# A change to a kernel

A Trainium2 kernel in raw Bass. Each change is traced through the code before it is run; then its result is given, and at the end why.

## The inputs

From the reference program:

~~~python
kernel_name = 'mk_seq_preln_d1_jaxref_r8_4eab13'
_drawn_inputs = setup_inputs
def setup_inputs(seed: int=0):
    np.random.seed(seed)
    _w = jnp.asarray
    def _L0_attn_setup():
        import jax, jax.numpy as jnp
        import numpy as np
        EMBED_DIM = 128
        BLOCK_SIZE = 256
        key = jax.random.key(seed)
        kx, kk, kq, kv = jax.random.split(key, 4)
        s = 1.0 / np.sqrt(EMBED_DIM)
        x = jax.random.normal(kx, (4, BLOCK_SIZE, EMBED_DIM), dtype=jnp.float32)
        Wk = jax.random.uniform(kk, (EMBED_DIM, EMBED_DIM), jnp.float32, -s, s)
        Wq = jax.random.uniform(kq, (EMBED_DIM, EMBED_DIM), jnp.float32, -s, s)
        Wv = jax.random.uniform(kv, (EMBED_DIM, EMBED_DIM), jnp.float32, -s, s)
        return {'x': x, 'Wk': Wk, 'Wq': Wq, 'Wv': Wv}
    _L0_attn_in = _L0_attn_setup()
    def _L0_ffn_setup():
        import jax, jax.numpy as jnp
        import numpy as np
        B, S, DIM = (2, 256, 128)
        HID = 256
        E, NSH, TOPK = (8, 2, 2)
        def _ffn(x, w1, w2, w3):
            return jax.nn.silu(x @ w1.T) * (x @ w3.T) @ w2.T
        key = jax.random.key(seed)
        ks = jax.random.split(key, 8)
        sc = 0.02
        return {'x': jax.random.normal(ks[0], (B, S, DIM), jnp.float32), 'router_w': jax.random.normal(ks[1], (E, DIM), jnp.float32) * sc, 'expert_bias': jnp.zeros((E,), jnp.float32), 'w1': jax.random.normal(ks[2], (E, HID, DIM), jnp.float32) * sc, 'w3': jax.random.normal(ks[3], (E, HID, DIM), jnp.float32) * sc, 'w2': jax.random.normal(ks[4], (E, DIM, HID), jnp.float32) * sc, 'sw1': jax.random.normal(ks[5], (NSH, HID, DIM), jnp.float32) * sc, 'sw3': jax.random.normal(ks[6], (NSH, HID, DIM), jnp.float32) * sc, 'sw2': jax.random.normal(ks[7], (NSH, DIM, HID), jnp.float32) * sc}
    _L0_ffn_in = _L0_ffn_setup()
    _d = {'L0_attn_x': _L0_attn_in['x'], 'L0_attn_Wk': _L0_attn_in['Wk'], 'L0_attn_Wq': _L0_attn_in['Wq'], 'L0_attn_Wv': _L0_attn_in['Wv'], 'L0_ffn_router_w': _L0_ffn_in['router_w'], 'L0_ffn_expert_bias': _L0_ffn_in['expert_bias'], 'L0_ffn_w1': _L0_ffn_in['w1'], 'L0_ffn_w3': _L0_ffn_in['w3'], 'L0_ffn_w2': _L0_ffn_in['w2'], 'L0_ffn_sw1': _L0_ffn_in['sw1'], 'L0_ffn_sw3': _L0_ffn_in['sw3'], 'L0_ffn_sw2': _L0_ffn_in['sw2']}
    _x0 = _d['L0_attn_x']
    _d['L0_attn_x'] = jax.random.normal(jax.random.fold_in(jax.random.key(seed), 1), (4, 1024, 128), dtype=_x0.dtype)
    del _x0
    return _d
def setup_inputs(seed=0):
    import zlib
    import numpy as np
    out = dict(_drawn_inputs(seed))
    spreads = {'L0_ffn_expert_bias': (0.0, 0.8)}
    factors = {'L0_ffn_router_w': 8.0,
     'L0_ffn_w1': 8.0,
     'L0_ffn_w3': 8.0,
     'L0_ffn_w2': 8.0,
     'L0_ffn_sw1': 4.847,
     'L0_ffn_sw3': 4.826,
     'L0_ffn_sw2': 4.836}
    for name, (base, spread) in spreads.items():
        noise = np.random.default_rng([zlib.crc32(name.encode()), seed]).standard_normal(out[name].shape)
        drawn = base * np.exp(spread * noise) if base else spread * noise
        out[name] = jnp.asarray(drawn.astype(out[name].dtype))
    for name, factor in factors.items():
        out[name] = (out[name] * factor).astype(out[name].dtype)
    return out
~~~

## The kernel

This version passes the check below. Parts that the changes do not touch are left out, as marked.

~~~python
from contextlib import ExitStack
import concourse.bass as bass
from concourse import mybir
F32 = mybir.dt.float32
F32R = mybir.dt.float32r
BF16 = mybir.dt.bfloat16
I32 = mybir.dt.int32
U32 = mybir.dt.uint32
ALU = mybir.AluOpType
ACT = mybir.ActivationFunctionType
AXX = mybir.AxisListType.X
P = 128
CREDIT = 3
EPS = 1e-5
MASKED = -3.0e38
def done(n):
    return n + 1 + CREDIT
class Chain:
    def __init__(self, eng, sem, per):
        self.eng, self.sem, self.per = eng, sem, per
    def start(self, n):
        self.base, self.k = CREDIT + n * self.per, 0
    def inc(self, ins):
        self.k += 1
        ins.then_inc(self.sem, 1)
    def link(self, ins):
        self.inc(ins)
        self.wait()
    def wait(self):
        self.eng.wait_ge(self.sem, self.base + self.k)
    def end(self):
        self.wait()
        assert self.k == self.per, self.k
def build(nc, x, wk, wq, wv, router_w, expert_bias, w1, w3, w2, sw1, sw3, sw2, out, xbuf, ybuf):
    B, T, C = x.shape
    E, HID, _ = w1.shape
    NSH = sw1.shape[0]
    NX = NSH + E
    NTOK = B * T
    NT = NTOK // P
    TB = T // P
    KTOP = 2
    REGION = NTOK + P
    ROW = C + 2
    SLOTS = 4 * -(-((KTOP * NTOK + E * (P - 1)) // P) // 4)
    PAIRS = SLOTS // 2
    SPARE = SLOTS - KTOP * NTOK // P
    GT = 4
    NG = NT // GT
    WCOLS = 2 * HID + HID // P * C
    WBLK = WCOLS // P
    SCALE = float(C) ** -0.5
# ... lines 53 to 55 left out
    with ExitStack() as ctx:
        def sb(name, shape, dt=F32):
            return ctx.enter_context(nc.sbuf_tensor(name, shape, dt))
        def sem(name):
            return ctx.enter_context(nc.semaphore(name))
        x_all = sb("x_all", [P, NT, C])
        w_parts = sb("w_parts", [P, NX, WBLK, 2, P], F32R)
        raw = [sb(f"raw{n}", [P, WBLK, P]) for n in range(2)]
        wqkv = sb("wqkv", [P, 3, C])
        rw_raw = sb("rw_raw", [P, C])
        bias_col = sb("bias_col", [E, 1])
        SM = 3 * C
        sm_hi = sb("sm_hi", [P, SM], F32R)
        sm_lo = sb("sm_lo", [P, SM], F32R)
        ident = sb("ident", [P, P])
# ... lines 71 to 91 left out
        prob = [sb(f"prob{n}", [P, T]) for n in range(2)]
        pT_hi = [sb(f"pT_hi{n}", [P, T], F32R) for n in range(2)]
        pT_lo = [sb(f"pT_lo{n}", [P, T], F32R) for n in range(2)]
        nmax = sb("nmax", [P, TB])
        rsum = sb("rsum", [P, TB])
        rinv = sb("rinv", [P, TB])
# ... lines 98 to 125 left out
        hid = [sb(f"hid{n}", [P, 512]) for n in range(2)]
# ... lines 127 to 150 left out
        NC = 8
        CT = NT // NC
        RING = 4
# ... lines 154 to 157 left out
        PARTS = [(n, 0, CT) for n in range(NC - 1)] + [(NC - 1, 0, CT // 2), (NC - 1, CT // 2, CT)]
        PARTS = [(0, 0, CT // 2), (0, CT // 2, CT)] + PARTS[1:]
        NPART = len(PARTS)
        ps = ctx.enter_context(nc.psum_tensor("ps", [P, 8 * 512], F32))
        def bank(n, cols=512, first=0):
            return ps[:, n * 512 + first:n * 512 + first + cols]
        def tile_of(a, t):
            return a[:, bass.ds(t, 1), :].rearrange("p o c -> p (o c)")
        HBLK = WBLK // 2
        def routed_half(b, j, part):
            half = w_parts[:, :, j % 2 * HBLK:(j % 2 + 1) * HBLK, part, :]
            return half[:, bass.ds(NSH + 2 * b + j // 2, 1), :, :].rearrange("p o m c -> p (o m) c")
        def blocks(a):
            return a.rearrange("p (m c) -> p m c", c=P)
        ORDER = [n // 2 if n % 2 == 0 else TB - 1 - n // 2 for n in range(TB)]
        def chunks(k):
            i = ORDER[k]
            if k % 2 == 0:
                return [(1, 0, i + 1)]
            return [(4, 0, 4), (5, 4, i + 1)]
        FILL_BANK = (7, 1, 7, 1, 4, 5)
        CH = [sum(len(chunks(m)) for m in range(k)) for k in range(TB)]
        NCH = CH[-1] + len(chunks(TB - 1))
        def halves(a, k):
            return a.rearrange("p (s h) -> p s h", s=2)[:, :, k * HID:(k + 1) * HID]
        def alone(eng):
            eng.sem_inc(S["passed"], 1)
        s_x0 = sem("s_x0")
        s_x1 = sem("s_x1")
        s_small = sem("s_small")
        s_raw = [sem(f"s_raw{n}") for n in range(2)]
        s_pad0 = sem("s_pad0")
        s_rows = [sem(f"s_rows{n}") for n in range(2)]
        s_padw = sem("s_padw")
# ... lines 192 to 194 left out
        s_out = [sem(f"s_out{n}") for n in range(2)]
        S = {n: sem("s_" + n) for n in (
            "c_const c_norm2 c_yid c_st1 c_st2 c_agg c_n2 c_cnt c_rt1 c_rt2 c_tab c_tab2 c_fin passed "
            "zeroed const smT smhi smlo wT whi wlo wfT wfhi wflo "
            "st1 pow1 shift1 norm1 fill fhi flo score nmax prob pT pThi pTlo rinv pv x2 "
            "filled2 st2 pow2 shift2 "
            "norm2 row1 t2 t2hi t2lo lt lthi r3 rt1 rk rt2 tanh rows_sent gu silu mul hhi hlo yT yThi back addb "
            "padpos tabr tab tx xhi xlo emeta eh esilu emul eth ehhi ehlo ey ylo eyout ysent yall "
            "fin").split()}
        block = ctx.enter_context(nc.Block())
        def credit(eng, *which):
            for n in which:
                eng.sem_inc(S[n], CREDIT)
        @block.sync
        def _(sp):
            sp.dma_start(x_all[:, 0:TB, :], x_rows[:, 0:TB, :]).then_inc(s_x0, 16)
            for n, w in enumerate((wq, wk, wv)):
                sp.dma_start(wqkv[:, n, :], w).then_inc(s_small, 16)
            sp.wait_ge(S["zeroed"], 1)
            sp.dma_start(rw_raw[0:E, :], router_w).then_inc(s_small, 16)
            sp.dma_start(bias_col[:], expert_bias.rearrange("(e o) -> e o", o=1)).then_inc(s_small, 16)
            def load_expert(par, a1, a3, a2):
                for n, a in enumerate((a1, a3)):
                    sp.dma_start(raw[par][:, 2 * n:2 * n + 2, :],
                                 a.rearrange("o (j p) c -> p (o j) c", p=P)).then_inc(s_raw[par], 16)
                sp.dma_start(raw[par][:, 4:6, :].rearrange("p j c -> p (j c)"),
                             a2.rearrange("o p h -> p (o h)")).then_inc(s_raw[par], 16)
            for n in range(NSH):
                load_expert(n, sw1[n:n + 1], sw3[n:n + 1], sw2[n:n + 1])
            sp.dma_start(x_all[:, TB:NT, :], x_rows[:, TB:NT, :]).then_inc(s_x1, 16)
            with sp.Fori(0, B) as b:
                for k in range(2):
                    sp.wait_ge(S["wT"], done(k))
                    sp.wait_ge(S["wfT"], done(4 * b + 2 * k - 3))
                    e = bass.ds(2 * b + k, 1)
                    load_expert(k, w1[e, :, :], w3[e, :, :], w2[e, :, :])
            sp.wait_ge(S["const"], 1)
            for n in range(8):
                r = E * REGION + n * P
                sp.dma_start(xbuf[r:r + P, :], padrow[:]).then_inc(s_pad0, 16)
            sp.wait_ge(s_pad0, 8 * 16)
            sp.wait_ge(S["padpos"], 1)
            for e in range(E):
                r = sp.value_load(padpos[0:1, e:e + 1], min_val=0, max_val=E * REGION - P)
                sp.dma_start(xbuf[bass.ds(r, P), :], padrow[:]).then_inc(s_padw, 16)
            sp.wait_ge(S["tabr"], 1)
            first = [sp.value_load(slot_ri[0:1, q:q + 1], min_val=0, max_val=E * REGION + 7 * P) for q in range(4)]
            sp.wait_ge(s_padw, E * 16)
            for par in range(2):
                sp.wait_ge(s_rows[par], NG // 2 * GT * KTOP * 16)
            for q in range(4):
                sp.dma_start(xg[:, q, :], xbuf[bass.ds(first[q], P), :]).then_inc(s_xg[q], 16)
            def load_slots(i, off):
                p, par = 2 * i + off, off % 2
                sp.wait_ge(S["tx"], done(p - 2))
                sp.wait_ge(S["emeta"], done(p - 2))
                for k in range(2):
                    r = sp.value_load(slot_ri[0:1, bass.ds(2 * p + k, 1)], min_val=0, max_val=E * REGION + 7 * P)
                    q = 2 * par + k
                    sp.dma_start(xg[:, q, :], xbuf[bass.ds(r, P), :]).then_inc(s_xg[q], 16)
            with sp.Fori(0, PAIRS // 2 - 1) as i:
                load_slots(i, 2)
                load_slots(i, 3)
            sp.wait_ge(S["yall"], 1)
            for n in range(NC):
                if n >= RING:
                    sp.wait_ge(S["fin"], done(n - RING + 1))
                for k in range(KTOP):
                    src = ybuf[k * NTOK + n * CT * P:k * NTOK + (n + 1) * CT * P, :]
                    sp.dma_start(yb[k][n % RING], src.rearrange("(t p) c -> p t c", p=P)).then_inc(s_yb[k][n], 16)
            for h in range(2):
                sp.wait_ge(s_out[h], NPART // 2 * 16)
        @block.gpsimd
        def _(pl):
# ... lines 269 to 289 left out
            cc.wait()
            pl.nop().then_inc(S["const"], 1)
            def rstd_1():
                pl.tensor_tensor(rstd[:], veps[:], mhalf[:], ALU.pow).then_inc(S["pow1"], 1)
            def rstd_2(b):
                pl.wait_ge(S["st2"], done(b))
                alone(pl)
                bt = bass.ds(b * TB, TB)
                pl.tensor_tensor(rstd2_p[:, bt], veps2_p[:, bt], mhalf[:], ALU.pow).then_inc(S["pow2"], 1)
            pl.wait_ge(S["st1"], done(0))
            rstd_1()
            with pl.Fori(0, B - 1) as b:
                pl.wait_ge(S["st1"], done(b + 1))
                rstd_1()
                rstd_2(b)
            rstd_2(B - 1)
            rstd_2(B)
            c2 = Chain(pl, S["c_norm2"], KTOP)
            def row_names(i, off):
# ... lines 309 to 313 left out
            def send(i, off):
                g, par = 2 * i + off, off % 2
                pl.wait_ge(S["row1"], done(KTOP * g + 1))
                pl.wait_ge(S["rt2"], done(g))
                alone(pl)
# ... lines 319 to 364 left out
            pl.nop().then_inc(S["yall"], 1)
        @block.scalar
        def _(act):
            credit(act, "c_n2", "smhi", "whi", "wfhi", "fhi", "prob", "pThi", "norm2", "row1", "t2hi", "lthi", "tanh",
                   "silu", "hhi", "yThi", "xhi", "esilu", "ehhi", "ylo")
            def normalise(b, first, last):
                if first == 0:
                    act.wait_ge(S["shift1"], done(b - 1))
                    act.wait_ge(S["fill"], done(6 * b - 3))
                    alone(act)
                for t in range(first, last):
                    act.activation(xn[:, t, :], tile_of(x_all, b * TB + t), ACT.Identity,
                                   bias=shift[:, t:t + 1], scale=rstd[:, t:t + 1]).then_inc(S["norm1"], 1)
            for n, factor in enumerate((1.0, SCALE, 1.0)):
                act.wait_ge(S["smT"], done(0))
                act.activation(sm_hi[:, n * C:(n + 1) * C], bank(7, C, n * C), ACT.Copy, scale=factor).then_inc(S["smhi"], 1)
            for n in range(NSH):
                act.wait_ge(S["wT"], done(n))
                act.activation(w_parts[:, n, :, 0, :], blocks(bank(2 + 2 * n, WCOLS)), ACT.Copy).then_inc(S["whi"], 1)
            def wf_hi(b, j):
                act.wait_ge(S["wfT"], done(4 * b + j))
                alone(act)
                act.activation(routed_half(b, j, 0), blocks(bank(7, HBLK * P)), ACT.Copy).then_inc(S["wfhi"], 1)
            def fill_hi(b, f):
                act.wait_ge(S["fill"], done(6 * b + f))
                dst = (xT_hi, yT_hi, v_hi)[f // 2]
                if f < 4:
                    act.wait_ge(S["score"], done(TB * b - 1))
                else:
                    act.wait_ge(S["pv"], done(TB * b - 1))
                act.activation(dst[:, f % 2 * 512:f % 2 * 512 + 512], bank(FILL_BANK[f]), ACT.Copy).then_inc(S["fhi"], 1)
            def exp(b, k):
                i, n = ORDER[k], TB * b + k
                act.wait_ge(S["nmax"], done(n))
                act.wait_ge(S["pT"], done(NCH * b + (CH[k - 1] if k else 0) - 1))
                act.wait_ge(S["rinv"], done(n - 2))
                act.activation(prob[k % 2][:, 0:(i + 1) * P], bank(2 * (k % 2), (i + 1) * P), ACT.Exp,
                               bias=nmax[:, i:i + 1], accum_out=rsum[:, i:i + 1]).then_inc(S["prob"], 1)
            def pT_split(b, k, h):
                bk, j0, j1 = chunks(k)[h]
                act.wait_ge(S["pT"], done(NCH * b + CH[k] + h))
                act.wait_ge(S["pv"], done(TB * b + k - 2))
                act.activation(pT_hi[k % 2][:, j0 * P:j1 * P], bank(bk, (j1 - j0) * P), ACT.Copy).then_inc(S["pThi"], 1)
            c_n2 = Chain(act, S["c_n2"], GT)
            def normalise2(i, off, first=0, last=GT):
# ... lines 410 to 416 left out
                if last == GT:
                    c_n2.end()
                    act.nop().then_inc(S["norm2"], 1)
            def t2_hi(i, off, bk=6):
                g = 2 * i + off
                act.wait_ge(S["t2"], done(g))
                act.activation(x2T_hi[off % 2][:], bank(bk), ACT.Copy).then_inc(S["t2hi"], 1)
            def first_exps(b):
                exp(b, 0)
                fill_hi(b, 4)
                exp(b, 1)
                fill_hi(b, 5)
            def batch_act(b, more):
                pT_split(b, 0, 0)
                wf_hi(b, 0)
                for k in range(2, TB):
                    for h in range(len(chunks(k - 1))):
                        pT_split(b, k - 1, h)
                    if k <= 3:
                        wf_hi(b, k - 1)
                    exp(b, k)
                    if k == 4:
                        wf_hi(b, k - 1)
                    if more and 5 <= k <= 6:
                        normalise(b + 1, 4 * (k - 5), 4 * (k - 4))
                    if not more and k == 5:
                        act.wait_ge(S["shift2"], 1)
                        normalise2(0, 0)
                    if not more and k == 6:
                        normalise2(0, 1)
                if more:
                    fill_hi(b + 1, 0)
                else:
                    t2_hi(0, 0, 7)
                pT_split(b, TB - 1, 0)
                if more:
                    fill_hi(b + 1, 1)
                pT_split(b, TB - 1, 1)
                if more:
                    fill_hi(b + 1, 2)
                    fill_hi(b + 1, 3)
                    first_exps(b + 1)
            for f in range(4):
                fill_hi(0, f)
            first_exps(0)
            with act.Fori(0, B - 1) as b:
                batch_act(b, True)
            batch_act(B - 1, False)
            def rows(i, off):
                g, par = 2 * i + off, off % 2
                act.wait_ge(S["rows_sent"], done(g - 2))
                alone(act)
                for k in range(KTOP):
                    act.activation(xrow[k][par][:, :, 0:C], xn[:, par * GT:(par + 1) * GT, :], ACT.Copy).then_inc(S["row1"], 1)
            def lt_bias(i, off, bk=6):
                g = 2 * i + off
                act.wait_ge(S["lt"], done(g))
                act.wait_ge(S["r3"], done(g - 1))
                act.activation(logitT[:], bank(bk)[0:E, :], ACT.Identity, bias=bias_col[:]).then_inc(S["lthi"], 1)
            def unit_silu(g, u):
                n = 4 * g + u
                act.wait_ge(S["gu"], done(n))
                act.wait_ge(S["mul"], done(n - 2))
                act.activation(sil[u % 2][:], bank(2 * (u % 2)), ACT.Silu).then_inc(S["silu"], 1)
# ... lines 481 to 485 left out
            def weights(g):
                act.wait_ge(S["rt1"], done(g))
                act.activation(gapt[:], gap[:], ACT.Tanh, scale=0.5).then_inc(S["tanh"], 1)
# ... lines 489 to 555 left out
            def e_step(i, off, y1=True, h=True, x=True, y0=True, up=True):
                if y1:
                    y_small(i, off - 2, 1)
                if h:
                    h_hi(i, off)
                if x:
                    x_hi(i, off + 3)
                if y0:
                    y_small(i, off - 1, 0)
                if up:
                    e_silu(i, off + 2)
# ... lines 567 to 573 left out
            L = PAIRS // 2
# ... lines 575 to 587 left out
        @block.vector
        def _(ve):
            credit(ve, "c_st1", "c_st2", "c_agg", "c_cnt", "c_rt1", "c_rt2", "c_tab", "c_tab2", "c_fin")
            credit(ve, "smlo", "wlo", "wflo", "st1", "shift1", "norm1", "flo", "nmax", "pTlo", "rinv", "x2", "st2",
                   "t2lo", "rt1", "rt2", "mul", "hlo", "addb", "xlo", "emeta", "emul", "ehlo", "eyout", "fin")
            c1 = Chain(ve, S["c_st1"], 2 * TB)
            def stats1(b, first, last):
                if first == 0:
                    c1.start(b)
                for t in range(first, last):
                    c1.inc(ve.bn_stats(stats[:, t, :], tile_of(x_all, b * TB + t)))
            def aggr1(b):
# ... lines 600 to 603 left out
                c1.end()
                ve.tensor_scalar(veps[:], mv[:, :, 1], EPS, None, ALU.add).then_inc(S["st1"], 1)
            ve.memset(stats2[:], 1.0).then_inc(S["filled2"], 1)
            def shift_1(b):
                ve.wait_ge(S["pow1"], done(b))
                ve.scalar_tensor_tensor(out=shift[:], in0=mv[:, :, 0], scalar=-1.0, in1=rstd[:], op0=ALU.mult,
                                        op1=ALU.mult).then_inc(S["shift1"], 1)
            ve.wait_ge(s_x0, 16)
            stats1(0, 0, TB)
            aggr1(0)
            ve.wait_ge(S["smhi"], done(2))
            for n, factor in enumerate((1.0, SCALE, 1.0)):
                c = slice(n * C, (n + 1) * C)
                ve.scalar_tensor_tensor(out=sm_lo[:, c], in0=bank(7, C, n * C), scalar=factor, in1=sm_hi[:, c].bitcast(F32),
                                        op0=ALU.mult, op1=ALU.subtract).then_inc(S["smlo"], 1)
            ve.wait_ge(S["pow1"], done(0))
            for t in range(TB):
                ve.tensor_scalar(xn[:, t, :], x_all[:, t, :], mv[:, t, 0:1], rstd[:, t:t + 1],
                                 ALU.subtract, ALU.mult).then_inc(S["norm1"], 1)
            def shared_lo(n):
                ve.wait_ge(S["whi"], done(n))
                ve.tensor_tensor(w_parts[:, n, :, 1, :], blocks(bank(2 + 2 * n, WCOLS)), w_parts[:, n, :, 0, :].bitcast(F32),
                                 ALU.subtract).then_inc(S["wlo"], 1)
            def wf_lo(b, j):
                ve.wait_ge(S["wfhi"], done(4 * b + j))
                ve.tensor_tensor(routed_half(b, j, 1), blocks(bank(7, HBLK * P)), routed_half(b, j, 0).bitcast(F32),
                                 ALU.subtract).then_inc(S["wflo"], 1)
            def fill_lo(b, f):
                src_hi = (xT_hi, yT_hi, v_hi)[f // 2]
                dst = (xT_lo, yT_lo, v_lo)[f // 2]
                ve.wait_ge(S["fhi"], done(6 * b + f))
                c = slice(f % 2 * 512, f % 2 * 512 + 512)
                ve.tensor_tensor(dst[:, c], bank(FILL_BANK[f]), src_hi[:, c].bitcast(F32), ALU.subtract).then_inc(S["flo"], 1)
            def invert(b, k):
                i = ORDER[k]
                ve.reciprocal(rinv[:, i:i + 1], rsum[:, i:i + 1]).then_inc(S["rinv"], 1)
            def row_max(b, k):
                i, n = ORDER[k], TB * b + k
                ve.wait_ge(S["score"], done(n))
                ve.wait_ge(S["prob"], done(n - 2))
                ve.tensor_reduce(nmax[:, i:i + 1], bank(2 * (k % 2), (i + 1) * P), AXX, ALU.max,
                                 negate=True).then_inc(S["nmax"], 1)
            def pT_rest(b, k, h):
                bk, j0, j1 = chunks(k)[h]
                ve.wait_ge(S["pThi"], done(NCH * b + CH[k] + h))
                ve.tensor_tensor(pT_lo[k % 2][:, j0 * P:j1 * P], bank(bk, (j1 - j0) * P),
                                 pT_hi[k % 2][:, j0 * P:j1 * P].bitcast(F32), ALU.subtract).then_inc(S["pTlo"], 1)
            def add_attn(b, k):
                i, n = ORDER[k], TB * b + k
                ve.wait_ge(S["pv"], done(n))
                ve.wait_ge(S["rinv"], done(n))
                xt = tile_of(x_all, TB * b + i)
                ve.scalar_tensor_tensor(out=xt, in0=bank(6, P), scalar=rinv[:, i:i + 1], in1=xt,
                                        op0=ALU.mult, op1=ALU.add).then_inc(S["x2"], 1)
# ... lines 658 to 663 left out
            def aggr_2(b):
# ... lines 665 to 672 left out
                ve.tensor_copy(mean2_p[:, bt], mv2[:, :, 0])
                ve.tensor_scalar(veps2_p[:, bt], mv2[:, :, 1], EPS, None, ALU.add).then_inc(S["st2"], 1)
            def shift_2(first, last):
                ve.wait_ge(S["pow2"], done(last // TB))
# ... lines 677 to 679 left out
            def t2_lo(i, off, bk=6):
                g = 2 * i + off
                ve.wait_ge(S["t2hi"], done(g))
                ve.tensor_tensor(x2T_lo[off % 2][:], bank(bk), x2T_hi[off % 2][:].bitcast(F32),
                                 ALU.subtract).then_inc(S["t2lo"], 1)
            def batch_dve(b, more):
                c_x2.start(b)
                for k in range(1, TB):
                    if k >= 2:
                        row_max(b, k)
                    if k == 2:
                        add_attn(b, 0)
                        wf_lo(b, 1)
                    for h in range(len(chunks(k - 1))):
                        pT_rest(b, k - 1, h)
                    invert(b, k - 1)
                    if k >= 3:
                        add_attn(b, k - 2)
                    if k <= 4 and k != 2:
                        wf_lo(b, k - 1)
                    if more and k == 5:
                        shift_1(b + 1)
                    if k == 5:
# ... lines 703 to 730 left out
                    row_max(b + 1, 1)
                    fill_lo(b + 1, 4)
                    fill_lo(b + 1, 5)
            shared_lo(0)
            fill_lo(0, 0)
            fill_lo(0, 1)
            shared_lo(1)
            fill_lo(0, 2)
            fill_lo(0, 3)
            row_max(0, 0)
# ... lines 741 to 750 left out
            def route1(i, off):
                g = 2 * i + off
                c_rt1.start(g)
                ve.wait_ge(S["r3"], done(g))
                alone(ve)
                for t in range(GT):
# ... lines 757 to 909 left out
            def e_step(i, off, y1=True, h=True, x=True, y0=True, up=True):
                if y1:
                    y_out(i, off - 2, 1)
                if h:
                    h_lo(i, off)
                if x:
                    x_lo(i, off + 3)
                if y0:
                    y_out(i, off - 1, 0)
                if up:
                    e_mul(i, off + 2)
# ... lines 921 to 927 left out
            L = PAIRS // 2
# ... lines 929 to 944 left out
                ve.tensor_tensor(xc, xc, yb[1][n % RING][:, t0:t1], ALU.add).then_inc(S["fin"], 1)
        @block.tensor
        def _(pe):
            credit(pe, "wfT", "wT", "smT", "score", "pT", "pv", "fill", "t2", "lt", "r3", "rk", "gu", "yT", "back",
                   "tx", "eh", "eth", "ey")
            def product(dst, a_hi, a_lo, b_hi, b_lo, start=True, stop=True):
                pe.matmul(dst, a_lo, b_hi, start=start, stop=False)
                pe.matmul(dst, a_hi, b_lo, start=False, stop=False)
                return pe.matmul(dst, a_hi, b_hi, start=False, stop=stop)
            pe.wait_ge(S["const"], 1)
            pe.wait_ge(s_small, 5 * 16)
            pe.transpose(bank(7, P), wqkv[:, 2, :], ident[:])
            pe.matmul(bank(7, P, P), wqkv[:, 0, :], wqkv[:, 1, :], start=True, stop=True)
            pe.transpose(bank(7, P, 2 * P), rw_raw[:], ident[:]).then_inc(S["smT"], 1)
            wv_hi, wv_lo = sm_hi[:, 0:C], sm_lo[:, 0:C]
            m_hi, m_lo = sm_hi[:, C:2 * C], sm_lo[:, C:2 * C]
            r_hi, r_lo = sm_hi[:, 2 * C:SM], sm_lo[:, 2 * C:SM]
            for n in range(NSH):
                pe.wait_ge(s_raw[n], 3 * 16)
                for j in range(WBLK):
                    last = pe.transpose(bank(2 + 2 * n, P, j * P), raw[n][:, j, :], ident[:])
                last.then_inc(S["wT"], 1)
            def wf_transpose(b, j):
                pe.wait_ge(s_raw[j // 2], (b + 2) * 3 * 16)
                pe.wait_ge(S["wflo"], done(4 * b + j - 1))
                for m in range(3):
                    last = pe.transpose(bank(7, P, m * P), raw[j // 2][:, j % 2 * 3 + m, :], ident[:])
                last.then_inc(S["wfT"], 1)
            def fill(b, f):
                dst = bank(FILL_BANK[f])
                if f < 4:
                    pe.wait_ge(S["flo"], done(6 * b + f - (3 if f < 2 else 2)))
                else:
                    pe.wait_ge(S["pTlo"], done(NCH * b - 1))
                if f < 2:
                    pe.wait_ge(S["norm1"], done(TB * b + 4 * f + 3))
                    for j in range(4):
                        last = pe.transpose(dst[:, j * P:(j + 1) * P], xn[:, 4 * f + j, :], ident[:])
                elif f < 4:
                    c = slice(f % 2 * 512, f % 2 * 512 + 512)
                    last = product(dst, m_hi, m_lo, xT_hi[:, c], xT_lo[:, c])
                else:
                    for j in range(4):
                        c = slice((f % 2 * 4 + j) * P, (f % 2 * 4 + j + 1) * P)
                        last = product(dst[:, j * P:(j + 1) * P], xT_hi[:, c], xT_lo[:, c], wv_hi, wv_lo)
                last.then_inc(S["fill"], 1)
            def score(b, k):
                i, n = ORDER[k], TB * b + k
                pe.wait_ge(S["prob"], done(n - 2))
# ... lines 994 to 1003 left out
            def p_transpose(b, k, h):
                bk, j0, j1 = chunks(k)[h]
                if h == 0:
                    pe.wait_ge(S["prob"], done(TB * b + k))
                if k == 1:
                    pe.wait_ge(S["flo"], done(6 * b + 4 + h))
                pe.wait_ge(S["pTlo"], done(NCH * b + CH[k] + h - 3))
                for j in range(j0, j1):
                    last = pe.transpose(bank(bk, P, (j - j0) * P), prob[k % 2][:, j * P:(j + 1) * P], ident[:])
                last.then_inc(S["pT"], 1)
            def pv(b, k, h):
# ... lines 1015 to 1023 left out
                if j1 == i + 1:
                    last.then_inc(S["pv"], 1)
            def t2(i, off, bk=6):
                g, par = 2 * i + off, off % 2
                pe.wait_ge(S["norm2"], done(g))
                pe.wait_ge(S["lthi"], done(g - 1))
                for t in range(GT):
                    last = pe.transpose(bank(bk, P, t * P), xn[:, par * GT + t, :], ident[:])
                last.then_inc(S["t2"], 1)
            def logits_T(i, off, bk=6):
                g = 2 * i + off
                pe.wait_ge(S["t2lo"], done(g))
                product(bank(bk), r_hi, r_lo, x2T_hi[off % 2][:], x2T_lo[off % 2][:]).then_inc(S["lt"], 1)
            def batch_pe(b, more):
                for k in range(TB):
                    score(b, k)
                    if k == 1:
                        fill(b, 4)
                        fill(b, 5)
                    if k == TB - 1:
                        pe.wait_ge(S["wflo"], done(4 * b + 3))
                        if more:
                            fill(b + 1, 0)
                        else:
                            t2(0, 0, 7)
                    if k >= 1:
                        for h in range(len(chunks(k - 1))):
                            p_transpose(b, k - 1, h)
                    if 1 <= k <= 4:
                        wf_transpose(b, k - 1)
                    if k >= 2:
                        for h in range(len(chunks(k - 2))):
                            pv(b, k - 2, h)
                p_transpose(b, TB - 1, 0)
                if more:
                    pe.wait_ge(S["pTlo"], done(NCH * b + CH[TB - 2]))
                    fill(b + 1, 1)
                p_transpose(b, TB - 1, 1)
                pv(b, TB - 2, 0)
                if more:
                    fill(b + 1, 2)
                    fill(b + 1, 3)
                else:
                    pe.wait_ge(S["pTlo"], done(NCH * b + CH[TB - 2]))
                    logits_T(0, 0, 1)
                pv(b, TB - 1, 0)
                pv(b, TB - 1, 1)
            pe.wait_ge(S["smlo"], done(2))
            for f in range(4):
                fill(0, f)
            pe.wait_ge(S["wlo"], done(NSH - 1))
            with pe.Fori(0, B - 1) as b:
                batch_pe(b, True)
            batch_pe(B - 1, False)
            def logits(i, off):
                g = 2 * i + off
                pe.wait_ge(S["lthi"], done(g))
                pe.wait_ge(S["rt2"], done(g - 1))
                alone(pe)
                for t in range(GT):
                    last = pe.transpose(bank(7, E, t * E), logitT[:, t * P:(t + 1) * P], ident[0:E, 0:E])
                last.then_inc(S["r3"], 1)
            def ranks(i, off):
                g = 2 * i + off
                pe.wait_ge(S["rt1"], done(g))
                pe.wait_ge(S["rt2"], done(g - 1))
                hot2 = hot_b[:].rearrange("p t e -> p (t e)")
                pe.matmul(bank(7, GT * E, 64), upper_b[:], hot2, start=True, stop=False)
                for t in range(GT - 1):
                    pe.matmul(bank(7, (GT - 1 - t) * E, 64 + (t + 1) * E).rearrange("p (t e) -> p t e", e=E), ones_b[:],
                              hot_b[:, t:t + 1, :].broadcast_to([P, GT - 1 - t, E]), start=False, stop=t == GT - 2)
                pe.matmul(bank(7, GT * E, 128), ones_b[:], hot2, start=True, stop=True).then_inc(S["rk"], 1)
            def unit_up(i, off, u):
                g = 2 * i + off
                pe.wait_ge(S["mul"], done(4 * g + u - 2))
                xs, j = u // 2, u % 2
                for n in range(2):
                    m = 2 * n + j
                    last = product(bank(2 * (u % 2) + n), w_parts[:, xs, m, 0, :], w_parts[:, xs, m, 1, :],
                                   x2T_hi[off % 2][:], x2T_lo[off % 2][:])
                last.then_inc(S["gu"], 1)
# ... lines 1105 to 1112 left out
            def shared_back(i, off):
                g = 2 * i + off
                pe.wait_ge(S["yThi"], done(g))
                pe.wait_ge(S["addb"], done(g - 1))
                for t in range(GT):
                    last = pe.transpose(bank(5, P, t * P), shT[:, t * P:(t + 1) * P], ident[:])
                last.then_inc(S["back"], 1)
            def shared_pe(i, off, route):
                unit_up(i, off, 2)
# ... lines 1122 to 1134 left out
                    ranks(i, off + 1)
                shared_back(i, off)
            logits(0, 0)
            unit_up(0, 0, 0)
            unit_up(0, 0, 1)
            pe.wait_ge(S["x2"], done(NT - 1))
            ranks(0, 0)
            with pe.Fori(0, NG // 2 - 1) as i:
# ... lines 1143 to 1146 left out
            def expert(word, off, m):
                return bass.ds(pe.snap((word >> (12 * (off % 2) + 3 * m)) & 7), 1)
            def x_transpose(i, off):
                p, par = 2 * i + off, off % 2
                for k in range(2):
                    pe.wait_ge(s_xg[2 * par + k], (i + off // 2 + 1) * 16)
                pe.wait_ge(S["xlo"], done(p - 1))
                for k in range(2):
                    last = pe.transpose(bank(4, P, k * P), xg[:, 2 * par + k, 0:C], ident[:])
                last.then_inc(S["tx"], 1)
# ... lines 1157 to 1188 left out
            def step_word(i):
                return pe.value_load(step_wi[0:1, bass.ds(i, 1)])
            def e_step(i, off, word, y1=True, h=True, x=True, y0=True, u=True):
                if y1:
                    down(i, off - 2, 1, word)
                if h:
                    h_transpose(i, off)
                if x:
                    x_transpose(i, off + 3)
                if u:
                    up(i, off + 2, 0, word)
                if y0:
                    down(i, off - 1, 0, word)
                if u:
                    up(i, off + 2, 1, word)
            pe.wait_ge(S["tab"], 1)
            pe.wait_ge(S["addb"], done(NG - 1))
            x_transpose(0, 0)
            x_transpose(0, 1)
            word = step_word(0)
# ... lines 1209 to 1216 left out
            L = PAIRS // 2
# ... lines 1218 to 1227 left out
            word = step_word(L + 1)
            e_step(L, 0, word, h=False, x=False, u=False)
            e_step(L, 1, word, h=False, x=False, y0=False, u=False)
INPUTS = ["L0_attn_x", "L0_attn_Wk", "L0_attn_Wq", "L0_attn_Wv", "L0_ffn_router_w", "L0_ffn_expert_bias",
          "L0_ffn_w1", "L0_ffn_w3", "L0_ffn_w2", "L0_ffn_sw1", "L0_ffn_sw3", "L0_ffn_sw2"]
def kernel(**inputs):
    import numpy as np
    import concourse.bacc as bacc
    from concourse.bass_utils import run_bass_kernel_spmd
    nc = bacc.Bacc("TRN2", target_bir_lowering=False, num_devices=1)
    arrays, args = {}, []
    for name in INPUTS:
        a = np.ascontiguousarray(inputs[name])
        arrays[name] = a
        args.append(nc.dram_tensor(name, a.shape, mybir.dt.from_np(a.dtype), kind="ExternalInput").ap())
    shape = arrays["L0_attn_x"].shape
    tokens, experts = shape[0] * shape[1], arrays["L0_ffn_w1"].shape[0]
    out = nc.dram_tensor("out", shape, F32, kind="ExternalOutput").ap()
    xbuf = nc.dram_tensor("xbuf", (experts * (tokens + P) + 8 * P, shape[2] + 2), F32).ap()
    ybuf = nc.dram_tensor("ybuf", (2 * tokens, shape[2]), F32).ap()
    build(nc, *args, out, xbuf, ybuf)
    r = run_bass_kernel_spmd(nc, [arrays], core_ids=[0])
    return r.results[0]["out"]
~~~

## The check

Each version is built for the chip and then run in the instruction-level simulator with its race detector on. The run must end, and the outputs must be finite and agree with the reference within bounds. A version can fail by a data race, a semaphore race, a deadlock, NaN or inf, wrong values, a read of memory that it has not written, or a refusal by the build. The simulator fills memory that was never written with NaN and refuses most reads of bytes that still belong to an earlier tile. The race detector takes semaphore waits and drains, with what follows from them, as order. Queue order serves between TensorE's matmuls and transposes, except in the row-tile case below; on another engine it does not order a compute instruction's write after an earlier compute instruction's read, whatever the distance. It also counts as data races, when nothing orders them, two engines on one PSUM bank and 32-partition quadrant, reads included; two matmuls from different row tiles of one tiling mode into one bank and quadrant; and two Pool instructions in which different Q7 cores both read or both write the same 16 partitions, the cores being counted from each operand's start partition. A wait on an engine's compute instruction covers its earlier compute instructions. Most reads of SBUF or PSUM bytes last written under another tensor's name are refused, padding included.

## Change 1, to the kernel above

~~~diff
--- before.py
+++ after.py
@@ -31,11 +31,11 @@
     def end(self):
         self.wait()
         assert self.k == self.per, self.k
-def build(nc, x, wk, wq, wv, router_w, expert_bias, w1, w3, w2, sw1, sw3, sw2, out, xbuf, ybuf):
+def build(nc, x, wk, wq, wv, router_w, expert_bias, wall, out, xbuf, ybuf, HID):
     B, T, C = x.shape
-    E, HID, _ = w1.shape
-    NSH = sw1.shape[0]
-    NX = NSH + E
+    E = router_w.shape[0]
+    NX = wall.shape[1]
+    NSH = NX - E
     NTOK = B * T
     NT = NTOK // P
     TB = T // P
@@ -60,7 +60,8 @@
             return ctx.enter_context(nc.semaphore(name))
         x_all = sb("x_all", [P, NT, C])
         w_parts = sb("w_parts", [P, NX, WBLK, 2, P], F32R)
-        raw = [sb(f"raw{n}", [P, WBLK, P]) for n in range(2)]
+        RAWS = 4
+        raw = [sb(f"raw{n}", [P, WBLK, P]) for n in range(RAWS)]
         wqkv = sb("wqkv", [P, 3, C])
         rw_raw = sb("rw_raw", [P, C])
         bias_col = sb("bias_col", [E, 1])
@@ -163,10 +164,6 @@
             return ps[:, n * 512 + first:n * 512 + first + cols]
         def tile_of(a, t):
             return a[:, bass.ds(t, 1), :].rearrange("p o c -> p (o c)")
-        HBLK = WBLK // 2
-        def routed_half(b, j, part):
-            half = w_parts[:, :, j % 2 * HBLK:(j % 2 + 1) * HBLK, part, :]
-            return half[:, bass.ds(NSH + 2 * b + j // 2, 1), :, :].rearrange("p o m c -> p (o m) c")
         def blocks(a):
             return a.rearrange("p (m c) -> p m c", c=P)
         ORDER = [n // 2 if n % 2 == 0 else TB - 1 - n // 2 for n in range(TB)]
@@ -185,7 +182,7 @@
         s_x0 = sem("s_x0")
         s_x1 = sem("s_x1")
         s_small = sem("s_small")
-        s_raw = [sem(f"s_raw{n}") for n in range(2)]
+        s_raw = [sem(f"s_raw{n}") for n in range(RAWS)]
         s_pad0 = sem("s_pad0")
         s_rows = [sem(f"s_rows{n}") for n in range(2)]
         s_padw = sem("s_padw")
@@ -195,7 +192,7 @@
         s_out = [sem(f"s_out{n}") for n in range(2)]
         S = {n: sem("s_" + n) for n in (
             "c_const c_norm2 c_yid c_st1 c_st2 c_agg c_n2 c_cnt c_rt1 c_rt2 c_tab c_tab2 c_fin passed "
-            "zeroed const smT smhi smlo wT whi wlo wfT wfhi wflo "
+            "zeroed const smT smhi smlo whi wlo "
             "st1 pow1 shift1 norm1 fill fhi flo score nmax prob pT pThi pTlo rinv pv x2 "
             "filled2 st2 pow2 shift2 "
             "norm2 row1 t2 t2hi t2lo lt lthi r3 rt1 rk rt2 tanh rows_sent gu silu mul hhi hlo yT yThi back addb "
@@ -213,21 +210,15 @@
             sp.wait_ge(S["zeroed"], 1)
             sp.dma_start(rw_raw[0:E, :], router_w).then_inc(s_small, 16)
             sp.dma_start(bias_col[:], expert_bias.rearrange("(e o) -> e o", o=1)).then_inc(s_small, 16)
-            def load_expert(par, a1, a3, a2):
-                for n, a in enumerate((a1, a3)):
-                    sp.dma_start(raw[par][:, 2 * n:2 * n + 2, :],
-                                 a.rearrange("o (j p) c -> p (o j) c", p=P)).then_inc(s_raw[par], 16)
-                sp.dma_start(raw[par][:, 4:6, :].rearrange("p j c -> p (j c)"),
-                             a2.rearrange("o p h -> p (o h)")).then_inc(s_raw[par], 16)
+            def load_expert(n):
+                if n >= RAWS:
+                    sp.wait_ge(S["wlo"], n - RAWS + 1)
+                sp.dma_start(raw[n % RAWS][:].rearrange("p m c -> p (m c)"), wall[:, n, :]).then_inc(s_raw[n % RAWS], 16)
             for n in range(NSH):
-                load_expert(n, sw1[n:n + 1], sw3[n:n + 1], sw2[n:n + 1])
+                load_expert(n)
             sp.dma_start(x_all[:, TB:NT, :], x_rows[:, TB:NT, :]).then_inc(s_x1, 16)
-            with sp.Fori(0, B) as b:
-                for k in range(2):
-                    sp.wait_ge(S["wT"], done(k))
-                    sp.wait_ge(S["wfT"], done(4 * b + 2 * k - 3))
-                    e = bass.ds(2 * b + k, 1)
-                    load_expert(k, w1[e, :, :], w3[e, :, :], w2[e, :, :])
+            for n in range(NSH, NX):
+                load_expert(n)
             sp.wait_ge(S["const"], 1)
             for n in range(8):
                 r = E * REGION + n * P
@@ -293,15 +284,22 @@
                 pl.tensor_tensor(rstd[:], veps[:], mhalf[:], ALU.pow).then_inc(S["pow1"], 1)
             def rstd_2(b):
                 pl.wait_ge(S["st2"], done(b))
-                alone(pl)
-                bt = bass.ds(b * TB, TB)
+                bt = slice(b * TB, (b + 1) * TB)
                 pl.tensor_tensor(rstd2_p[:, bt], veps2_p[:, bt], mhalf[:], ALU.pow).then_inc(S["pow2"], 1)
+            def weight_rest(n):
+                pl.wait_ge(S["whi"], n + 1)
+                pl.tensor_tensor(w_parts[:, n, :, 1, :], raw[n % RAWS][:], w_parts[:, n, :, 0, :].bitcast(F32),
+                                 ALU.subtract).then_inc(S["wlo"], 1)
             pl.wait_ge(S["st1"], done(0))
             rstd_1()
-            with pl.Fori(0, B - 1) as b:
+            for n in range(NX // 2):
+                weight_rest(n)
+            for b in range(B - 1):
                 pl.wait_ge(S["st1"], done(b + 1))
                 rstd_1()
                 rstd_2(b)
+                for n in range(NX // 2 + 2 * b, min(NX // 2 + 2 * b + 2, NX)):
+                    weight_rest(n)
             rstd_2(B - 1)
             rstd_2(B)
             c2 = Chain(pl, S["c_norm2"], KTOP)
@@ -365,7 +363,7 @@
             pl.nop().then_inc(S["yall"], 1)
         @block.scalar
         def _(act):
-            credit(act, "c_n2", "smhi", "whi", "wfhi", "fhi", "prob", "pThi", "norm2", "row1", "t2hi", "lthi", "tanh",
+            credit(act, "c_n2", "smhi", "fhi", "prob", "pThi", "norm2", "row1", "t2hi", "lthi", "tanh",
                    "silu", "hhi", "yThi", "xhi", "esilu", "ehhi", "ylo")
             def normalise(b, first, last):
                 if first == 0:
@@ -378,13 +376,9 @@
             for n, factor in enumerate((1.0, SCALE, 1.0)):
                 act.wait_ge(S["smT"], done(0))
                 act.activation(sm_hi[:, n * C:(n + 1) * C], bank(7, C, n * C), ACT.Copy, scale=factor).then_inc(S["smhi"], 1)
-            for n in range(NSH):
-                act.wait_ge(S["wT"], done(n))
-                act.activation(w_parts[:, n, :, 0, :], blocks(bank(2 + 2 * n, WCOLS)), ACT.Copy).then_inc(S["whi"], 1)
-            def wf_hi(b, j):
-                act.wait_ge(S["wfT"], done(4 * b + j))
-                alone(act)
-                act.activation(routed_half(b, j, 0), blocks(bank(7, HBLK * P)), ACT.Copy).then_inc(S["wfhi"], 1)
+            def weight_hi(n):
+                act.wait_ge(s_raw[n % RAWS], (n // RAWS + 1) * 16)
+                act.activation(w_parts[:, n, :, 0, :], raw[n % RAWS][:], ACT.Copy).then_inc(S["whi"], 1)
             def fill_hi(b, f):
                 act.wait_ge(S["fill"], done(6 * b + f))
                 dst = (xT_hi, yT_hi, v_hi)[f // 2]
@@ -428,15 +422,13 @@
                 fill_hi(b, 5)
             def batch_act(b, more):
                 pT_split(b, 0, 0)
-                wf_hi(b, 0)
+                n0 = 3 * b
                 for k in range(2, TB):
                     for h in range(len(chunks(k - 1))):
                         pT_split(b, k - 1, h)
-                    if k <= 3:
-                        wf_hi(b, k - 1)
+                    if 2 <= k <= 4 and n0 + k - 2 < NX:
+                        weight_hi(n0 + k - 2)
                     exp(b, k)
-                    if k == 4:
-                        wf_hi(b, k - 1)
                     if more and 5 <= k <= 6:
                         normalise(b + 1, 4 * (k - 5), 4 * (k - 4))
                     if not more and k == 5:
@@ -459,7 +451,7 @@
             for f in range(4):
                 fill_hi(0, f)
             first_exps(0)
-            with act.Fori(0, B - 1) as b:
+            for b in range(B - 1):
                 batch_act(b, True)
             batch_act(B - 1, False)
             def rows(i, off):
@@ -588,7 +580,7 @@
         @block.vector
         def _(ve):
             credit(ve, "c_st1", "c_st2", "c_agg", "c_cnt", "c_rt1", "c_rt2", "c_tab", "c_tab2", "c_fin")
-            credit(ve, "smlo", "wlo", "wflo", "st1", "shift1", "norm1", "flo", "nmax", "pTlo", "rinv", "x2", "st2",
+            credit(ve, "smlo", "st1", "shift1", "norm1", "flo", "nmax", "pTlo", "rinv", "x2", "st2",
                    "t2lo", "rt1", "rt2", "mul", "hlo", "addb", "xlo", "emeta", "emul", "ehlo", "eyout", "fin")
             c1 = Chain(ve, S["c_st1"], 2 * TB)
             def stats1(b, first, last):
@@ -620,14 +612,6 @@
             for t in range(TB):
                 ve.tensor_scalar(xn[:, t, :], x_all[:, t, :], mv[:, t, 0:1], rstd[:, t:t + 1],
                                  ALU.subtract, ALU.mult).then_inc(S["norm1"], 1)
-            def shared_lo(n):
-                ve.wait_ge(S["whi"], done(n))
-                ve.tensor_tensor(w_parts[:, n, :, 1, :], blocks(bank(2 + 2 * n, WCOLS)), w_parts[:, n, :, 0, :].bitcast(F32),
-                                 ALU.subtract).then_inc(S["wlo"], 1)
-            def wf_lo(b, j):
-                ve.wait_ge(S["wfhi"], done(4 * b + j))
-                ve.tensor_tensor(routed_half(b, j, 1), blocks(bank(7, HBLK * P)), routed_half(b, j, 0).bitcast(F32),
-                                 ALU.subtract).then_inc(S["wflo"], 1)
             def fill_lo(b, f):
                 src_hi = (xT_hi, yT_hi, v_hi)[f // 2]
                 dst = (xT_lo, yT_lo, v_lo)[f // 2]
@@ -689,14 +673,11 @@
                         row_max(b, k)
                     if k == 2:
                         add_attn(b, 0)
-                        wf_lo(b, 1)
                     for h in range(len(chunks(k - 1))):
                         pT_rest(b, k - 1, h)
                     invert(b, k - 1)
                     if k >= 3:
                         add_attn(b, k - 2)
-                    if k <= 4 and k != 2:
-                        wf_lo(b, k - 1)
                     if more and k == 5:
                         shift_1(b + 1)
                     if k == 5:
@@ -731,10 +712,8 @@
                     row_max(b + 1, 1)
                     fill_lo(b + 1, 4)
                     fill_lo(b + 1, 5)
-            shared_lo(0)
             fill_lo(0, 0)
             fill_lo(0, 1)
-            shared_lo(1)
             fill_lo(0, 2)
             fill_lo(0, 3)
             row_max(0, 0)
@@ -945,7 +924,7 @@
                 ve.tensor_tensor(xc, xc, yb[1][n % RING][:, t0:t1], ALU.add).then_inc(S["fin"], 1)
         @block.tensor
         def _(pe):
-            credit(pe, "wfT", "wT", "smT", "score", "pT", "pv", "fill", "t2", "lt", "r3", "rk", "gu", "yT", "back",
+            credit(pe, "smT", "score", "pT", "pv", "fill", "t2", "lt", "r3", "rk", "gu", "yT", "back",
                    "tx", "eh", "eth", "ey")
             def product(dst, a_hi, a_lo, b_hi, b_lo, start=True, stop=True):
                 pe.matmul(dst, a_lo, b_hi, start=start, stop=False)
@@ -959,17 +938,6 @@
             wv_hi, wv_lo = sm_hi[:, 0:C], sm_lo[:, 0:C]
             m_hi, m_lo = sm_hi[:, C:2 * C], sm_lo[:, C:2 * C]
             r_hi, r_lo = sm_hi[:, 2 * C:SM], sm_lo[:, 2 * C:SM]
-            for n in range(NSH):
-                pe.wait_ge(s_raw[n], 3 * 16)
-                for j in range(WBLK):
-                    last = pe.transpose(bank(2 + 2 * n, P, j * P), raw[n][:, j, :], ident[:])
-                last.then_inc(S["wT"], 1)
-            def wf_transpose(b, j):
-                pe.wait_ge(s_raw[j // 2], (b + 2) * 3 * 16)
-                pe.wait_ge(S["wflo"], done(4 * b + j - 1))
-                for m in range(3):
-                    last = pe.transpose(bank(7, P, m * P), raw[j // 2][:, j % 2 * 3 + m, :], ident[:])
-                last.then_inc(S["wfT"], 1)
             def fill(b, f):
                 dst = bank(FILL_BANK[f])
                 if f < 4:
@@ -1041,7 +1009,6 @@
                         fill(b, 4)
                         fill(b, 5)
                     if k == TB - 1:
-                        pe.wait_ge(S["wflo"], done(4 * b + 3))
                         if more:
                             fill(b + 1, 0)
                         else:
@@ -1049,8 +1016,6 @@
                     if k >= 1:
                         for h in range(len(chunks(k - 1))):
                             p_transpose(b, k - 1, h)
-                    if 1 <= k <= 4:
-                        wf_transpose(b, k - 1)
                     if k >= 2:
                         for h in range(len(chunks(k - 2))):
                             pv(b, k - 2, h)
@@ -1071,7 +1036,6 @@
             pe.wait_ge(S["smlo"], done(2))
             for f in range(4):
                 fill(0, f)
-            pe.wait_ge(S["wlo"], done(NSH - 1))
             with pe.Fori(0, B - 1) as b:
                 batch_pe(b, True)
             batch_pe(B - 1, False)
@@ -1135,6 +1099,7 @@
                     ranks(i, off + 1)
                 shared_back(i, off)
             logits(0, 0)
+            pe.wait_ge(S["wlo"], NSH)
             unit_up(0, 0, 0)
             unit_up(0, 0, 1)
             pe.wait_ge(S["x2"], done(NT - 1))
@@ -1202,6 +1167,7 @@
                 if u:
                     up(i, off + 2, 1, word)
             pe.wait_ge(S["tab"], 1)
+            pe.wait_ge(S["wlo"], NX)
             pe.wait_ge(S["addb"], done(NG - 1))
             x_transpose(0, 0)
             x_transpose(0, 1)
@@ -1228,23 +1194,27 @@
             word = step_word(L + 1)
             e_step(L, 0, word, h=False, x=False, u=False)
             e_step(L, 1, word, h=False, x=False, y0=False, u=False)
-INPUTS = ["L0_attn_x", "L0_attn_Wk", "L0_attn_Wq", "L0_attn_Wv", "L0_ffn_router_w", "L0_ffn_expert_bias",
-          "L0_ffn_w1", "L0_ffn_w3", "L0_ffn_w2", "L0_ffn_sw1", "L0_ffn_sw3", "L0_ffn_sw2"]
+INPUTS = ["L0_attn_x", "L0_attn_Wk", "L0_attn_Wq", "L0_attn_Wv", "L0_ffn_router_w", "L0_ffn_expert_bias"]
 def kernel(**inputs):
     import numpy as np
     import concourse.bacc as bacc
     from concourse.bass_utils import run_bass_kernel_spmd
     nc = bacc.Bacc("TRN2", target_bir_lowering=False, num_devices=1)
-    arrays, args = {}, []
-    for name in INPUTS:
-        a = np.ascontiguousarray(inputs[name])
-        arrays[name] = a
-        args.append(nc.dram_tensor(name, a.shape, mybir.dt.from_np(a.dtype), kind="ExternalInput").ap())
+    arrays = {name: np.ascontiguousarray(inputs[name]) for name in INPUTS}
+    up1 = np.concatenate([inputs["L0_ffn_sw1"], inputs["L0_ffn_w1"]], 0)
+    up3 = np.concatenate([inputs["L0_ffn_sw3"], inputs["L0_ffn_w3"]], 0)
+    down = np.concatenate([inputs["L0_ffn_sw2"], inputs["L0_ffn_w2"]], 0)
+    nx, hid, dim = up1.shape
+    cols = (up1.transpose(2, 0, 1), up3.transpose(2, 0, 1),
+            down.reshape(nx, dim, hid // P, P).transpose(3, 0, 2, 1).reshape(P, nx, -1))
+    arrays["wall"] = np.ascontiguousarray(np.concatenate(cols, 2))
+    args = [nc.dram_tensor(name, a.shape, mybir.dt.from_np(a.dtype), kind="ExternalInput").ap()
+            for name, a in arrays.items()]
     shape = arrays["L0_attn_x"].shape
-    tokens, experts = shape[0] * shape[1], arrays["L0_ffn_w1"].shape[0]
+    tokens, experts = shape[0] * shape[1], inputs["L0_ffn_w1"].shape[0]
     out = nc.dram_tensor("out", shape, F32, kind="ExternalOutput").ap()
     xbuf = nc.dram_tensor("xbuf", (experts * (tokens + P) + 8 * P, shape[2] + 2), F32).ap()
     ybuf = nc.dram_tensor("ybuf", (2 * tokens, shape[2]), F32).ap()
-    build(nc, *args, out, xbuf, ybuf)
+    build(nc, *args, out, xbuf, ybuf, hid)
     r = run_bass_kernel_spmd(nc, [arrays], core_ids=[0])
     return r.results[0]["out"]
~~~

### Trace

1. The diff in its order, with B=4, TB=8, NT=32, E=8, NSH=2, NX=10, HID=256, WCOLS=768, WBLK=6:
- `build` signature: takes `wall` and `HID`; NX comes from `wall.shape[1]`.
- `raw`: four buffers of [128, 6, 128] F32 in place of two; `s_raw` likewise.
- `routed_half` and semaphores `wT wfT wfhi wflo` are removed.
- SP: one DMA per expert, gated by `wlo`; the weight `Fori` is gone.
- Pool: `rstd_2` uses static slices; new `weight_rest(n)`; the `Fori` becomes a Python loop.
- ACT: the `whi` credit is dropped; `weight_hi(n)` reads `raw` inside `batch_act`; the outer loop is static.
- DVE: `shared_lo`, `wf_lo` and the credits of `wlo`, `wflo` are removed.
- PE: weight transposes (banks 2 to 5 and 7) are removed, as are two waits; `wlo` waits are added before `unit_up(0,0,0)` and before `x_transpose(0,0)`.
- Host: builds `wall` [128, 10, 768].

2. Host layout. `up1.transpose(2, 0, 1)` is [128, 10, 256], so a partition is a contraction index and a column a hidden unit. The old transpose of block j of w1 gave the same. `down.reshape(nx, dim, 2, 128).transpose(3, 0, 2, 1)` places the hidden index within a block on partitions, then expert, block, output dim; the old transpose of `raw[4:6]` gave that too. Columns sum to 256+256+256=768=WCOLS. The dict order matches the positional parameters: six inputs, then `wall`. The values are right.

3. Space. Two more `raw` tensors add 2·6·128·4 = 6144 bytes per partition. Many allocations are left out (lines 71 to 91, 98 to 125, 127 to 150 and 154 to 157), so the total cannot be formed.

4. Does SP overwrite `raw` while it is read? For n=4 it waits `wlo` >= 1. That increment comes from `weight_rest(0)`, which waited `whi` >= 1, which comes from `weight_hi(0)`, which waited `s_raw[0]` >= 16. Both readers of `raw[0]` are finished and the first DMA's count was complete before the second DMA starts. At n=9 the wait is `wlo` >= 6, covering n=5 on the same buffer `raw[1]`. The semaphores `whi` and `wlo` lose their printed credits together with their `done()` waits, so absolute counts fit. This closes.

5. Operand legality. `weight_rest` reads two SBUF operands and writes SBUF, all [128, 6, 128]; GpSimd never touches PSUM there. `.bitcast(F32)` on the high part is the form that DVE used. Every operand starts at partition 0, so each Q7 core works on its own 16 partitions. ACT reads `raw` after its DMA has landed. Nothing is refused here on the printed lines.

6. Banks whose waits went. `fill(b+1, 0)` writes bank 7 and lost the `wflo` wait. It still waits `flo` at done(6(b+1)-3), the increment of fill_lo(b,3), which covers the bank-7 reader fill_lo(b,2); ACT's read of bank 7 precedes that through `fhi`. The first `fill(0,0)` follows `smlo` done(2), after bank 7's readers for the small weights. Banks 2 to 5 no longer carry weights before the first score and fills. This closes.

7. PE's reads of `w_parts`. The shared units wait `wlo` >= 2, the expert phase `wlo` >= 10. Each `wlo` stands after its `whi`, so both parts are written. Some back-end lines are left out, but they come after these waits.

8. ACT's schedule of `weight_hi`. With `n0 = 3 * b` and k=2,3,4: b=0 gives n=0,1,2; b=1 gives 3,4,5; b=2 gives 6,7,8; b=3 gives only 9. All ten occur. After the k=4 step of batch 0, `whi` = 3, and it reaches 4 only in batch 1 at k=2.

9. Pool's schedule. It waits `st1` done(0), runs the first `rstd_1()` (`pow1` up by one), then runs `for n in range(NX // 2): weight_rest(n)`, that is n=0..4, before the loop holding the second `rstd_1()`. The waits are `whi` >= 1, 2, 3, 4, 5. Question: can ACT reach `whi` = 4 before Pool's second `rstd_1()`?

10. Batch 0 on ACT, `more` true. At k=5, after `exp(0, 5)`, comes `normalise(1, 0, 4)`. Since `first == 0` it executes `act.wait_ge(S["shift1"], done(b - 1))`, with b=1: done(0) = 0+1+3 = 4. `shift1` holds DVE's credit of 3, so one real increment is required. Does an earlier one exist? Batch 0's normalisation on DVE uses `xn` from `mv` and `rstd` directly and increments `norm1` only. The first printed `shift1` increment is `shift_1(b + 1)` at k=5 of DVE's batch 0.

11. That call, `shift_1(1)`, waits `S["pow1"]` at done(1) = 5. By the numbering, done(0)=4 is the first `rstd_1` and done(1) the second; the startup wait `ve.wait_ge(S["pow1"], done(0))` confirms it. Pool's own credit call is in the left-out part, but the code's scheme fixes it at CREDIT=3. The printed increments of `pow1` are all in `rstd_1()`, and only one call precedes the `weight_rest` loop.

12. The cycle with numbers. Pool finishes `weight_rest(2)` and stops in `weight_rest(3)` on `whi` >= 4, holding 3. ACT stops in `normalise(1, 0, 4)` on `shift1` >= 4, holding 3. DVE stops in `shift_1(1)` on `pow1` >= 5, holding 4. Pool's queue is in order, so its second `rstd_1()` cannot pass the wait; ACT is in order too, so `weight_hi(3)` in batch 1 cannot come forward.

13. Could DMA or PE break it? `raw[3]` is loaded without any `wlo` wait, so data is present; ACT never reaches the instruction. PE increments neither `whi` nor `pow1`. SP passes `wlo` >= 3 for n=6 and then stops at n=7 on `wlo` >= 4, a bystander. In the previous code Pool went straight from the first `rstd_1()` to `st1` and the second, without needing ACT's weights, so this dependency is new.

14. Later loop trips, if they were reached: b=0 of Pool's loop takes n=5,6, b=1 takes 7,8, b=2 takes 9. `rstd_1()` for batch 2 follows `weight_rest(5)` and `(6)`, and n=6 is produced by ACT only in batch 2, after `normalise(2)`. The same cycle would recur.

15. Weighing. Operand layout, `raw` reuse, bank 7 and the PE waits hold on the printed lines. The space total is open. The circular wait Pool → ACT → DVE → Pool in the first batch does not depend on timing and is met before any later access. The forecast is that the run stops in batch 0 in a deadlock.

Verdict before the run: it deadlocks (chance of passing: 2 in 100).

### Result

The version deadlocked.

~~~text
DeadlockException: Deadlock detected!
simulate(): machine quiescent with 26 timeline(s) still parked — deadlock:
  core 0 I-2118: parked on SemWait { wait: SyncWait { sync_type: semaphore, id: 159, ant_name: Some("s_pow1"), wait_mode: sem_ge_reg, wait_value: None, wait_reg: Some("DVE_tmp_2115") }, receive_overhead_ns: 7 }
  core 0 I-3377: parked on SemWait { wait: SyncWait { sync_type: semaphore, id: 161, ant_name: Some("s_norm1"), wait_mode: sem_ge_reg, wait_value: None, wait_reg: Some("PE_tmp_3374") }, receive_overhead_ns: 29 }
  core 0 I-431: parked on SemWait { wait: SyncWait { sync_type: semaphore, id: 156, ant_name: Some("s_whi"), wait_mode: sem_ge_imm, wait_value: Some(4), wait_reg: None }, receive_overhead_ns: 35 }
[cut]
~~~

## Trying a fix

Step 12 found it: I-2118 is DVE parked on `s_pow1` in `shift_1(1)`, and I-431 is Pool parked on `s_whi` at 4 in `weight_rest(3)`. Pool's low parts must follow ACT's three per batch, with each `rstd_1()` before the next batch's three.

~~~diff
--- before.py
+++ after.py
@@ -293,5 +293,5 @@
             pl.wait_ge(S["st1"], done(0))
             rstd_1()
-            for n in range(NX // 2):
+            for n in range(3):
                 weight_rest(n)
             for b in range(B - 1):
@@ -299,5 +299,5 @@
                 rstd_1()
                 rstd_2(b)
-                for n in range(NX // 2 + 2 * b, min(NX // 2 + 2 * b + 2, NX)):
+                for n in range(3 * (b + 1), min(3 * (b + 1) + 3, NX)):
                     weight_rest(n)
             rstd_2(B - 1)
~~~

Pool takes n=0 to 2, then 3 to 5, 6 to 8 and 9, each group after the `rstd_1()` that ACT's batch needs. `weight_hi(9)` comes at k=2, before the `shift2` wait at k=5, so `rstd_2(B - 1)` is not blocked. SP's `wlo` counts still precede every needed load. All ten are covered. The build got through, so space holds; a race behind the removed waits on left-out lines remains the main risk. Chance of passing: 85 in 100.

The patched version passed the check.

The run confirms that regrouping the low parts frees Pool; the patched version was not run on a chip. The patch cures the fault and adds no wait, giving up only the old split of five and then pairs. "must follow ACT's three per batch" is too strict: keeping `weight_rest(3)` behind the second `rstd_1()` suffices for the first cycle. The two hunks ran only together. The forecast's remaining race risk was a guess at left-out lines.

## Why change 1 failed

The deciding rule is that an in-order queue may not hold a wait whose producer needs a later instruction of the same queue. It follows from Pool's single stream and the waits in `normalise` and `shift_1`. Before the change, DVE made the low parts, so no wait on a weight stood in Pool's own stream ahead of its `rstd_1()` calls. A chip would hang too (not run): the waits in the code cannot be met, and the Trainium skill's page "Debugging Trainium Hangs" names unsatisfiable semaphore waits as a cause.

The trace in hindsight. The forecast of the deadlock was right. Step 12 decided it, built on steps 8 to 11. The message shows a wait for `s_whi` to reach 4 and a wait on `s_pow1` whose count sits in a register and is not printed; the `shift1` wait is not among the printed ones. Step 11 inferred Pool's credit of 3 from the scheme, since its credit call is left out. Step 3 left the space total open; the simulator ran this version, so the two extra `raw` buffers fit. Step 14's later cycle was never reached, and the patched version does not have it: there n=6 stands after the batch 2 `rstd_1()`. What steps 4, 6 and 7 accepted agrees with the patched version's pass.

To carry over. When work is moved onto an in-order engine stream that also feeds a per-batch handshake, list per batch how many items the producer has issued before its own next wait, and compare that with how many the consumer demands before it sends the signal that this wait depends on.
